# A change to a kernel

A Trainium2 kernel in Tile for eight cores. Each change is traced through the code before it is run; then its result is given, and at the end why.

## The inputs

From the reference program:

~~~python
kernel_name = 'mk_adaln_d1_jaxref_r8_f899e5'
~~~

The reference program's inputs, by name, type and shape, before any split over the cores:

~~~text
L0_attn_x: bfloat16 [8, 512, 128]
L0_attn_w_qkv: bfloat16 [384, 128]
L0_attn_w_swiglu: bfloat16 [256, 128]
L0_attn_w_out: bfloat16 [128, 128]
L0_ffn_gate_w: bfloat16 [16, 128]
L0_ffn_w1: bfloat16 [16, 128, 512]
L0_ffn_w2: bfloat16 [16, 512, 128]
L0_c: bfloat16 [8, 128]
L0_wmod: bfloat16 [128, 768]
~~~

## The kernel

This version passes the check below.

~~~python
import concourse.bass as bass
from concourse import mybir
from concourse.libnrt import PhysicalAddress
from concourse.replica_groups import get_dma_mask_from_physical, logical_to_physical_core_id
F32 = mybir.dt.float32
F32R = mybir.dt.float32r
BF = mybir.dt.bfloat16
I32 = mybir.dt.int32
I16 = mybir.dt.int16
ACT = mybir.ActivationFunctionType
OP = mybir.AluOpType
ET = mybir.EngineType
AX = mybir.AxisListType
RMS_EPS = 1.1920929e-07
LN_EPS = 1e-5
NE = 16
NG = 8
CAP = 320.0
PAD = 64.0
Z = 32
ORDER = [7, 1, 2, 3, 4, 5, 6, 0]
HS = [slice(0, 256), slice(256, 512)]
HP = [slice(0, 320), slice(320, 512)]
def input_shard_spec():
    return {
        "L0_attn_x": (("core_a", "core_b", "hbm"), None, None),
        "L0_c": (("core_a", "core_b", "hbm"), None),
    }
def kernel(tc, ins, outs):
    nc = tc.nc
    engines = {ET.PE, ET.Activation, ET.DVE, ET.Pool, ET.SP}
    with tc.tile_pool(name="s", bufs=1) as sp, tc.manual_schedule(engines=engines):
        k = {}
        with psum(tc, "p1") as pp:
            attention_and_routing(tc, nc, sp, pp, ins, k)
        with psum(tc, "p2") as pp:
            experts(tc, nc, sp, pp, k)
        with psum(tc, "p3") as pp:
            combine(tc, nc, sp, pp, k)
        gather(tc, nc, outs[0], k)
def psum(tc, name):
    return tc.tile_pool(name=name, bufs=1, space=bass.MemoryType.PSUM, reuse_waits="tile")
def bank(pp, tag, dt=F32, shape=(128, 512)):
    t = pp.tile([128, 2048 // mybir.dt.size(dt)], dt, name=tag, tag=tag)
    n = 1
    for d in shape[1:]:
        n *= d
    ap = t[:, 0:n]
    return ap.rearrange("p (a b) -> p a b", a=shape[1]) if len(shape) == 3 else ap
def ebank(pp, dt, shape):
    t = pp.tile([128, 512], dt, name="E", tag="E", bufs=2)
    n = shape[-1] * (shape[1] if len(shape) == 3 else 1)
    return t[:, 0:n].rearrange("p (a b) -> p a b", a=shape[1]) if len(shape) == 3 else t[:, 0:n]
def over_e(ap2):
    return ap2.rearrange("p (j o) -> p j o", o=1).broadcast_to([128, 4, NE])
def over_j(ap2):
    return ap2.rearrange("p (o e) -> p o e", o=1).broadcast_to([128, 4, NE])
def attention_and_routing(tc, nc, sp, pp, ins, K):
    V, S, G, T = nc.vector, nc.scalar, nc.gpsimd, nc.tensor
    x = ins["L0_attn_x"]
    def st(shape, dt, name):
        K[name] = sp.tile(shape, dt, name=name)
        return K[name]
    def ps(i, dt=F32, shape=(128, 512)):
        return bank(pp, "b%d" % i, dt, shape)
    xt = st([128, 4, 128], BF, "xt")
    nc.sync.dma_start(out=xt[:], in_=x[0, :, :].rearrange("(p j) d -> p j d", j=4))
    ccol = st([128, 1], BF, "ccol")
    S.dma_start(out=ccol[:], in_=ins["L0_c"][0, :].rearrange("(p o) -> p o", o=1))
    wq = st([128, 3, 128], BF, "wq")
    nc.sync.dma_start(out=wq[:], in_=ins["L0_attn_w_qkv"][:, :].rearrange("(a p) d -> p a d", p=128))
    wm = st([128, 768], BF, "wm")
    S.dma_start(out=wm[:], in_=ins["L0_wmod"][:, :])
    S.preload_act_table_set("natural_log_exp_and_others")
    ws = st([128, 2, 128], BF, "ws")
    nc.sync.dma_start(out=ws[:], in_=ins["L0_attn_w_swiglu"][:, :].rearrange("(a p) d -> p a d", p=128))
    wo = st([128, 128], BF, "wo")
    nc.sync.dma_start(out=wo[:], in_=ins["L0_attn_w_out"][:, :])
    gw = st([128, 128], BF, "gw")
    V.memset(gw[:], 0.0)
    nc.sync.dma_start(out=gw[:NE, :], in_=ins["L0_ffn_gate_w"][:, :])
    w1 = st([128, NE, 512], BF, "w1")
    w2 = st([128, NE, 4, 128], BF, "w2")
    for h in range(2):
        es = slice(h * 8, h * 8 + 8)
        nc.sync.dma_start(out=w1[:, es, :], in_=ins["L0_ffn_w1"][es, :, :].rearrange("e d f -> d e f"))
        nc.sync.dma_start(
            out=w2[:, es, :, :],
            in_=ins["L0_ffn_w2"][es, :, :].rearrange("e (p c) d -> p e c d", c=4),
        )
    onesf = st([128, 128], F32, "onesf")
    G.memset(onesf[:], 1.0)
    cint = st([1, 4], I32, "cint")
    for i, c in enumerate((1, 2, 512, -1)):
        G.memset(cint[:, i:i + 1], c)
    ident = st([128, 128], F32, "ident")
    G.affine_select(out=ident[:], in_=onesf[:], pattern=[[-1, 128]], channel_multiplier=1,
                    base=0, compare_op=OP.is_equal, fill=0.0)
    cst = st([128, 4], F32, "cst")
    V.memset(cst[:, 0:1], LN_EPS)
    V.memset(cst[:, 1:2], 1e-6)
    zb = st([128, 128], BF, "zb")
    V.memset(zb[:].bitcast(F32), 0.0)
    onesr = st([128, 2], F32R, "onesr")
    V.tensor_copy(out=onesr[:], in_=onesf[:, 0:2])
    identb = st([128, 128], BF, "identb")
    V.tensor_copy(out=identb[:], in_=ident[:])
    nidentb = st([128, 128], BF, "nidentb")
    V.tensor_scalar(out=nidentb[:], in0=ident[:], scalar1=-1.0, scalar2=None, op0=OP.mult)
    trs = st([128, 7, 128], F32R, "trs")
    ob = onesf[:].rearrange("p (o b) -> p o b", o=1)
    G.affine_select(out=trs[:, 0:3, :], in_=ob.broadcast_to([128, 3, 128]), pattern=[[0, 3], [1, 128]],
                    channel_multiplier=-1, base=0, compare_op=OP.is_gt, fill=0.0)
    G.affine_select(out=trs[:, 3:7, :], in_=ob.broadcast_to([128, 4, 128]), pattern=[[0, 4], [1, 128]],
                    channel_multiplier=-1, base=0, compare_op=OP.is_ge, fill=0.0)
    trsv = trs[:].rearrange("p a b -> p (a b)")
    ones128 = st([128, 128], F32, "ones128")
    G.memset(ones128[:], 1.0 / 128)
    RX = st([128, 144], F32R, "RX")
    G.tensor_copy(out=RX[:, 0:128], in_=ident[:])
    iot_i = st([128, 512], I32, "iot_i")
    G.iota(iot_i[:], pattern=[[1, 512]], base=0, channel_multiplier=0)
    iot16 = st([128, 512], I16, "iot16")
    G.tensor_copy(out=iot16[:], in_=iot_i[:])
    iotf = st([128, NE], F32, "iotf")
    G.tensor_copy(out=iotf[:], in_=iot_i[:, 0:NE])
    iop_i = st([128, 4], I32, "iop_i")
    G.iota(iop_i[:], pattern=[[128, 4]], base=0, channel_multiplier=1)
    iop = st([128, 4], F32, "iop")
    G.tensor_copy(out=iop[:], in_=iop_i[:])
    trisb = st([128, 128], BF, "trisb")
    G.tensor_copy(out=trisb[:], in_=trs[:, 0, :].bitcast(F32))
    onesb = st([128, 128], BF, "onesb")
    G.memset(onesb[:], 1.0)
    ones1r = st([1, 128], F32R, "ones1r")
    G.tensor_copy(out=ones1r[:], in_=onesf[0:1, :])
    why = "counts are clamped to the buffer sizes"
    def regs(eng_t, src, lo=0, hi=512):
        _, v = nc.values_load_multi_w_load_instructions(
            src, engines=[eng_t], min_val=lo, max_val=hi, skip_runtime_bounds_check_because=why)
        return v
    def warm(i, n):
        d = ps(i)
        for _ in range(n):
            T.matmul(d[:, 0:128], lhsT=zb[:], rhs=zb[:], start=True, stop=True)
    t1, _, _, tm1 = regs(ET.PE, cint[:], -1)
    warm(7, 16)
    xTp = ps(3, BF)
    for j in range(4):
        T.transpose(xTp[:, j * 128:(j + 1) * 128], xt[:, j, :], identb[:])
    cf = st([128, 6], F32, "cf")
    sc2 = st([128, 2], BF, "sc2")
    bs = st([128, 4, 6], F32, "bs")
    mv = st([128, 4, 2], F32, "mv")
    V.bn_stats(out=bs[:, 0, :], in_=xt[:, 0, :])
    V.tensor_scalar(out=cf[:, 0:1], in0=ccol[:], scalar1=-80.0, scalar2=None, op0=OP.max)
    for j in range(1, 4):
        V.bn_stats(out=bs[:, j, :], in_=xt[:, j, :])
    for j in range(4):
        V.bn_aggr(out=mv[:, j, :], in_=bs[:, j, :])
    xT = st([128, 512], F32R, "xT")
    S.activation(cf[:, 1:2], cf[:, 0:1], ACT.Exp, scale=-1.0)
    S.activation(cf[:, 2:3], cf[:, 1:2], ACT.Ln, bias=onesf[:, 0:1])
    S.activation(xT[:, HS[0]], xTp[:, HS[0]], ACT.Copy)
    S.activation(cf[:, 3:4], cf[:, 2:3], ACT.Exp, scale=-1.0)
    ls = st([128, 4], F32, "ls")
    S.activation(ls[:], mv[:, :, 1], ACT.Ln, bias=cst[:, 0:1])
    rstd = st([128, 4], F32, "rstd")
    S.activation(rstd[:], ls[:], ACT.Exp, scale=-0.5)
    V.tensor_tensor(out=sc2[:, 0:1], in0=ccol[:], in1=cf[:, 3:4], op=OP.mult)
    V.tensor_tensor(out=cf[:, 4:5], in0=ccol[:], in1=cf[:, 3:4], op=OP.mult)
    V.tensor_tensor(out=sc2[:, 1:2], in0=cf[:, 4:5], in1=sc2[:, 0:1], op=OP.subtract)
    xn = st([128, 4, 128], F32, "xn")
    nb1 = st([128, 4], F32, "nb1")
    V.scalar_tensor_tensor(out=nb1[:], in0=mv[:, :, 0], scalar=-1.0, in1=rstd[:], op0=OP.mult, op1=OP.mult)
    def xnorm(j):
        V.tensor_scalar(out=xn[:, j, :], in0=xt[:, j, :], scalar1=mv[:, j, 0:1], scalar2=rstd[:, j:j + 1],
                        op0=OP.subtract, op1=OP.mult)
    xnorm(0)
    G.tensor_scalar(out=xn[:, 2, :], in0=xt[:, 2, :], scalar1=mv[:, 2, 0:1], scalar2=rstd[:, 2:3],
                    op0=OP.subtract, op1=OP.mult)
    xnorm(1)
    S.activation(xn[:, 3, :], xt[:, 3, :], ACT.Identity, scale=rstd[:, 3:4], bias=nb1[:, 3:4])
    ohp = st([128, 4, 128], BF, "ohp")
    G.memset(ohp[:], 0.0)
    hp = st([128, 1024 + Z], BF, "hp")
    G.memset(hp[:].bitcast(F32), 0.0)
    eo = st([128, 1024], BF, "eo")
    G.memset(eo[:].bitcast(F32), 0.0)
    el = st([128, 512], BF, "el")
    G.memset(el[:].bitcast(F32), 0.0)
    er = st([128, 512], BF, "er")
    G.memset(er[:].bitcast(F32), 0.0)
    for i in range(4):
        eg = st([128, 1024], BF, "eg%d" % i)
        G.memset(eg[:].bitcast(F32), 0.0)
    ctab = st([128, 16], F32, "ctab")
    G.memset(ctab[:, 0:8], 1.0)
    G.memset(ctab[:, 8:16], 0.0)
    cmask = st([128, 8], F32, "cmask")
    pidv = G.partition_id()
    G.tensor_copy(out=cmask[:], in_=ctab[:, bass.ds(8 - pidv, 8)])
    allf = st([128, 8, 512], BF, "allf")
    G.memset(allf[:].bitcast(F32), 0.0)
    warm(7, 4)
    pw = ps(0, shape=(128, 3, 128))
    for a in range(3):
        T.matmul(pw[:, a, :], lhsT=wq[:, a, :], rhs=identb[:] if a else nidentb[:], start=True, stop=True)
    warm(7, 6)
    pw2 = ps(2, BF, (128, 3, 128))
    for a in range(2):
        T.transpose(pw2[:, a, :], ws[:, a, :], identb[:])
    warm(7, 1)
    pm = ps(1, shape=(128, 6, 2))
    for i in range(6):
        T.matmul(pm[:, i, :], lhsT=wm[:, i * 128:(i + 1) * 128], rhs=sc2[:], start=True, stop=True)
    T.transpose(pw2[:, 2, :], gw[:], identb[:])
    ph = [ps(4, shape=(128, 256)), ps(5, shape=(128, 256))]
    for j in (0, 1, 3, 2):
        T.transpose(ph[j // 2][:, (j % 2) * 128:(j % 2) * 128 + 128], xn[:, j, :], ident[:])
    warm(7, 6)
    a1, a2, a512, am1 = regs(ET.Activation, cint[:], -1)
    wqT = st([128, 3, 128], F32R, "wqT")
    S.activation(wqT[:], pw, ACT.Copy)
    mod = st([128, 6], F32, "mod")
    V.tensor_reduce(out=mod[:], in_=pm, axis=AX.X, op=OP.add)
    mca = st([128, 2], F32, "mca")
    V.tensor_scalar(out=mca[:], in0=mod[:, 1:5:3], scalar1=1.0, scalar2=None, op0=OP.add)
    sbr = st([128, 2], F32R, "sbr")
    G.tensor_copy(out=sbr[:], in_=mod[:, 3:4].broadcast_to([128, 2]))
    V.tensor_copy(out=xT[:, HS[1]], in_=xTp[:, HS[1]])
    hT = st([128, 512], F32R, "hT")
    S.activation(hT[:, HS[0]], ph[0], ACT.Identity, scale=mca[:, 0:1], bias=mod[:, 0:1])
    V.tensor_scalar(out=hT[:, HS[1]], in0=ph[1], scalar1=mca[:, 0:1], scalar2=mod[:, 0:1], op0=OP.mult, op1=OP.add)
    hsq = st([128, 512], F32R, "hsq")
    S.activation(hsq[:, HS[0]], hT[:, HS[0]].bitcast(F32), ACT.Square)
    V.tensor_tensor(out=hsq[:, HS[1]], in0=hT[:, HS[1]].bitcast(F32), in1=hT[:, HS[1]].bitcast(F32), op=OP.mult)
    pq = [ps(6), ps(7), ps(0), ps(1)]
    def qkv(j, a):
        return pq[j][:, a * 128:(a + 1) * 128]
    for j in range(4):
        T.matmul(pq[j][:, 0:384], lhsT=hT[:, j * 128:(j + 1) * 128],
                 rhs=wqT[:].rearrange("p a d -> p (a d)"), start=True, stop=True)
    pmh = ps(4, shape=(128, 4, 2))
    for j in range(4):
        T.matmul(pmh[:, j, :], lhsT=hsq[:, j * 128:(j + 1) * 128], rhs=onesr[:], start=True, stop=True)
    warm(3, 6)
    gsg = st([128, 2], F32, "gsg")
    gab = st([128, 2], F32, "gab")
    gg = st([128, 2], F32, "gg")
    g1 = st([128, 32], F32, "g1")
    ssk = st([128, 4], F32, "ssk")
    scr = st([128, 128], F32, "scr")
    for j in range(4):
        S.activation(scr[:], qkv(j, 1), ACT.Square, accum_out=ssk[:, j:j + 1])
    wsT = st([128, 2, 128], F32R, "wsT")
    qs = st([128, 4, 6], F32, "qs")
    qv = st([128, 4, 2], F32, "qv")
    sa = st([128, 12], F32, "sa")
    em = st([128, 4], F32, "em")
    sl = st([128, 12], F32, "sl")
    scl = st([128, 12], F32, "scl")
    V.tensor_scalar(out=gsg[:], in0=mod[:, 2:6:3], scalar1=0.0, scalar2=2.0, op0=OP.is_ge, op1=OP.mult)
    V.scalar_tensor_tensor(out=gab[:], in0=mod[:, 2:6:3], scalar=-1.0, in1=mod[:, 2:6:3], op0=OP.mult, op1=OP.max)
    V.bn_stats(out=qs[:, 0, :], in_=qkv(0, 0))
    V.tensor_scalar(out=gab[:], in0=gab[:], scalar1=0.25, scalar2=None, op0=OP.max)
    V.bn_stats(out=qs[:, 1, :], in_=qkv(1, 0))
    V.tensor_scalar(out=em[:], in0=pmh[:, :, 0], scalar1=RMS_EPS / 128, scalar2=RMS_EPS * RMS_EPS, op0=OP.mult, op1=OP.add)
    V.tensor_scalar(out=sa[:, 2:6], in0=pmh[:, :, 0], scalar1=1.0 / 128, scalar2=RMS_EPS, op0=OP.mult, op1=OP.add)
    V.scalar_tensor_tensor(out=sa[:, 0:2], in0=ssk[:, 0:2], scalar=1.0 / 128, in1=em[:, 0:2], op0=OP.mult, op1=OP.add)
    V.scalar_tensor_tensor(out=gg[:], in0=gsg[:], scalar=-1.0, in1=gab[:], op0=OP.add, op1=OP.mult)
    V.bn_stats(out=qs[:, 2, :], in_=qkv(2, 0))
    V.scalar_tensor_tensor(out=sa[:, 6:8], in0=ssk[:, 2:4], scalar=1.0 / 128, in1=em[:, 2:4], op0=OP.mult, op1=OP.add)
    V.bn_stats(out=qs[:, 3, :], in_=qkv(3, 0))
    def ln_exp(a, b, between=None):
        S.activation(sl[:, a:b], sa[:, a:b], ACT.Ln)
        if between:
            between()
        S.activation(scl[:, a:b], sl[:, a:b], ACT.Exp, scale=-0.5)
    w = st([128, 4, 128], F32R, "w")
    def exp_k(j):
        c = j if j < 2 else 4 + j
        S.activation(w[:, j, :], qkv(j, 1), ACT.Exp, scale=scl[:, c:c + 1])
    ln_exp(0, 6)
    ln_exp(6, 8, lambda: exp_k(0))
    for j in range(4):
        V.bn_aggr(out=qv[:, j, :], in_=qs[:, j, :])
    qm = st([128, 4], F32, "qm")
    V.tensor_tensor(out=qm[:], in0=qv[:, :, 0], in1=qv[:, :, 0], op=OP.mult)
    V.tensor_scalar(out=g1[:, 0:16], in0=pw2[:, 2, 0:NE], scalar1=mca[:, 1:2], scalar2=None, op0=OP.mult)
    V.tensor_tensor(out=qm[:], in0=qm[:], in1=qv[:, :, 1], op=OP.add)
    V.tensor_scalar(out=g1[:, 16:32], in0=pw2[:, 2, 0:NE], scalar1=mod[:, 3:4], scalar2=128.0, op0=OP.mult, op1=OP.mult)
    V.tensor_tensor(out=sa[:, 8:12], in0=qm[:], in1=em[:], op=OP.add)
    kv = st([128, 4, 128], F32R, "kv")
    eq = st([128, 4, 128], F32, "eq")
    wof = st([128, 128], F32, "wof")
    RH = st([128, 144], F32R, "RH")
    RG = st([128, 144], F32R, "RG")
    Gp = st([128, NE], F32, "Gp")
    lbias = st([128, NE], F32, "lbias")
    pcw = ps(5)
    pckv = ps(4)
    def cums(dst, src, j):
        T.matmul(dst, lhsT=src[:, j, :], rhs=trsv[:, (3 - j) * 128:(3 - j) * 128 + 512], start=j == 0, stop=j == 3)
    def mul_kv(j):
        V.scalar_tensor_tensor(out=kv[:, j, :], in0=qkv(j, 2), scalar=scl[:, 2 + j:3 + j],
                               in1=w[:, j, :].bitcast(F32), op0=OP.mult, op1=OP.mult)
    cw = st([128, 512], F32, "cw")
    den = st([128, 512], F32, "den")
    peq = [ps(6, shape=(128, 256)), ps(7, shape=(128, 256))]
    pg1 = ps(3, shape=(128, 32))
    def den_half(i):
        a = HS[i]
        V.scalar_tensor_tensor(out=den[:, a], in0=peq[i], scalar=1.0, in1=cw[:, a], op0=OP.add, op1=OP.mult)
    exp_k(1)
    exp_k(2)
    ln_exp(8, 12, lambda: exp_k(3))
    for j in range(4):
        mul_kv(j)
        cums(pcw, w, j)
    for j in range(4):
        S.activation(eq[:, j, :], qkv(j, 0), ACT.Exp, scale=scl[:, 8 + j:9 + j])
    S.activation(wsT[:], pw2[:, 0:2, :], ACT.Copy)
    for j in range(4):
        T.transpose(peq[j // 2][:, 128 * (j % 2):128 * (j % 2) + 128], eq[:, j, :], ident[:])
        if j == 0:
            T.matmul(pg1, lhsT=ones128[:], rhs=g1[:], start=True, stop=True)
        if j == 1:
            cums(pckv, kv, 0)
    cums(pckv, kv, 1)
    cums(pckv, kv, 2)
    cums(pckv, kv, 3)
    for a in HS:
        V.tensor_scalar(out=cw[:, a], in0=pcw[:, a], scalar1=1e-6, scalar2=None, op0=OP.add)
    den_half(0)
    V.tensor_tensor(out=Gp[:], in0=g1[:, 0:16], in1=pg1[:, 0:16], op=OP.subtract)
    den_half(1)
    V.tensor_copy(out=lbias[:], in_=pg1[:, 16:32])
    G.tensor_scalar(out=wof[:], in0=wo[:], scalar1=gg[:, 0:1], scalar2=None, op0=OP.mult)
    G.tensor_scalar(out=RH[:, 0:128], in0=ident[:], scalar1=gg[:, 0:1], scalar2=None, op0=OP.mult)
    G.tensor_copy(out=RX[:, 128:144], in_=Gp[:])
    G.tensor_scalar(out=RH[:, 128:144], in0=Gp[:], scalar1=gg[:, 0:1], scalar2=None, op0=OP.mult)
    for i in range(2):
        gl = st([128, 4, 512], BF, "gl%d" % i)
        G.memset(gl[:].rearrange("p a b -> p (a b)").bitcast(F32), 0.0)
    lnd = st([128, 512], F32, "lnd")
    rden = st([128, 512], F32, "rden")
    yT = st([128, 512], F32R, "yT")
    sg = st([128, 512], F32, "sg")
    gT = st([128, 512], F32R, "gT")
    for i, a in enumerate(HS):
        S.activation(lnd[:, a], den[:, a], ACT.Ln)
    S.activation(rden[:], lnd[:], ACT.Exp, scale=-1.0)
    S.preload_act_table_set("silu_and_others")
    px = [ps(0, shape=(128, 2, 144)), ps(1, shape=(128, 2, 144))]
    def add_px(t, r, first):
        for j in range(4):
            T.matmul(px[j // 2][:, j % 2, :], lhsT=t[:, j * 128:(j + 1) * 128], rhs=r[:],
                     start=first and j % 2 == 0, stop=False, skip_group_check=True)
    pwo = ps(2, shape=(128, 272))
    T.transpose(pwo[:, 0:128], wof[:], ident[:])
    T.matmul(pwo[:, 144:272], lhsT=mca[:, 1:2].broadcast_to([128, 128]), rhs=ident[:], start=True, stop=True)
    T.matmul(pwo[:, 128:144], lhsT=wof[:], rhs=Gp[:], start=True, stop=True)
    add_px(xT, RX, True)
    pg = [ps(6, shape=(128, 256)), ps(7, shape=(128, 256))]
    pu = [ps(3, shape=(128, 256)), ps(5, shape=(128, 256))]
    for i, a in enumerate(HS):
        V.tensor_tensor(out=yT[:, a], in0=pckv[:, a], in1=rden[:, a], op=OP.mult)
        T.matmul(pg[i], lhsT=wsT[:, 1, :], rhs=yT[:, a], start=True, stop=True)
        T.matmul(pu[i], lhsT=wsT[:, 0, :], rhs=yT[:, a], start=True, stop=True)
    add_px(hT, RH, False)
    warm(4, 6)
    V.tensor_copy(out=RG[:], in_=pwo[:, 0:144])
    mcB = st([128, 128], F32, "mcB")
    V.tensor_copy(out=mcB[:], in_=pwo[:, 144:272])
    for i, a in enumerate(HS):
        S.activation(sg[:, a], pg[i], ACT.Silu)
        V.tensor_tensor(out=gT[:, a], in0=pu[i], in1=sg[:, a], op=OP.mult)
        for j in (2 * i, 2 * i + 1):
            T.matmul(px[i][:, j % 2, :], lhsT=gT[:, j * 128:(j + 1) * 128], rhs=RG[:], start=False, stop=True,
                     skip_group_check=True)
    S.preload_act_table_set("natural_log_exp_and_others")
    warm(2, 30)
    x1 = st([128, 4, 128], F32, "x1")
    bs2 = st([128, 4, 6], F32, "bs2")
    mv2 = st([128, 4, 2], F32, "mv2")
    ls2 = st([128, 4], F32, "ls2")
    rs2 = st([128, 4], F32, "rs2")
    lg = st([128, 4, NE], F32, "lg")
    m8 = st([128, 4, 8], F32, "m8")
    ix = st([128, 4, 8], mybir.dt.uint32, "ix")
    nb = st([128, 4], F32, "nb")
    xnf = st([128, 4, 128], F32, "xnf")
    xnb = st([128, 4, 128], BF, "xnb")
    for js in ((0, 1), (2, 3)):
        sl2 = slice(js[0], js[1] + 1)
        for j in js:
            V.bn_stats(out=bs2[:, j, :], in_=px[j // 2][:, j % 2, 0:128])
        for j in js:
            V.bn_aggr(out=mv2[:, j, :], in_=bs2[:, j, :])
        S.activation(ls2[:, sl2], mv2[:, sl2, 1], ACT.Ln, bias=cst[:, 0:1])
        S.activation(rs2[:, sl2], ls2[:, sl2], ACT.Exp, scale=-0.5)
    for js in ((0, 1), (2, 3)):
        sl2 = slice(js[0], js[1] + 1)
        for j in js:
            V.scalar_tensor_tensor(out=lg[:, j, :], in0=px[j // 2][:, j % 2, 128:144], scalar=rs2[:, j:j + 1],
                                   in1=lbias[:], op0=OP.mult, op1=OP.add)
        V.scalar_tensor_tensor(out=nb[:, sl2], in0=mv2[:, sl2, 0], scalar=-1.0, in1=rs2[:, sl2],
                               op0=OP.mult, op1=OP.mult)
        for j in js:
            V.max(out=m8[:, j, :], in_=lg[:, j, :])
        for j in js:
            V.max_index(out=ix[:, j, :], in_max=m8[:, j, :], in_values=lg[:, j, :])
            S.activation(xnf[:, j, :], px[j // 2][:, j % 2, 0:128], ACT.Identity, scale=rs2[:, j:j + 1],
                         bias=nb[:, j:j + 1])
            G.tensor_tensor(out=xnb[:, j, :], in0=xnf[:, j, :], in1=mcB[:], op=OP.mult)
    for a in range(2):
        S.activation(x1[:, a * 2:a * 2 + 2, :], px[a][:, :, 0:128], ACT.Copy)
    oh = ohp[:, :, 0:NE]
    gt = st([128, 4, NE], BF, "gt")
    V.tensor_tensor(out=oh, in0=over_j(iotf[:]), in1=over_e(ix[:, :, 0]), op=OP.is_equal)
    V.tensor_tensor(out=gt[:], in0=over_j(iotf[:]), in1=over_e(ix[:, :, 0]), op=OP.is_gt)
    zl = st([128, 4, NE], F32, "zl")
    V.tensor_tensor(out=zl[:], in0=lg[:], in1=over_e(m8[:, :, 0]), op=OP.subtract)
    ez = st([128, 4, NE], F32, "ez")
    S.activation(ez[:], zl[:], ACT.Exp)
    phd = [ps(6, shape=(128, 320)), ps(7, shape=(128, 192))]
    for h in range(2):
        T.matmul(phd[h], lhsT=RX[:, 0:128], rhs=sbr[:, 0:1].broadcast_to([128, 320 - 128 * h]), start=True, stop=False,
                 skip_group_check=True)
    pr = ps(2, shape=(128, 4, NE))
    for j in range(4):
        T.matmul(pr, lhsT=trisb[:], rhs=over_j(ohp[:, j, 0:NE]), start=j == 0, stop=False, skip_group_check=True)
    for s in range(1, 4):
        T.matmul(pr[:, s:4, :], lhsT=identb[:], rhs=ohp[:, 0:4 - s, 0:NE], start=False, stop=False,
                 skip_group_check=True)
    for j in range(4):
        T.matmul(pr, lhsT=onesb[:], rhs=over_j(gt[:, j, :]), start=False, stop=j == 3, skip_group_check=True)
    pc = ps(3, shape=(128, 48))
    for j in range(4):
        T.matmul(pc[:, 0:16], lhsT=onesb[:], rhs=ohp[:, j, 0:NE], start=j == 0, stop=j == 3)
    for j in range(4):
        T.matmul(pc[:, 16:32], lhsT=onesb[:], rhs=gt[:, j, :], start=j == 0, stop=j == 3)
    for j in range(4):
        T.matmul(pc[:, 32:46], lhsT=onesb[:], rhs=ohp[:, j, 0:14], start=j == 0, stop=j == 3)
    for j in range(4):
        T.matmul(pc[:, 46:48], lhsT=onesb[:], rhs=ohp[:, j, 15:13:-1], start=j == 0, stop=j == 3)
    tmp = st([128, 4, NE], F32, "tmp")
    slot = st([128, 4], F32R, "slot")
    def rank(j):
        with nc.allow_low_precision(reason="slots are whole numbers below 512"):
            V.tensor_tensor_reduce(out=tmp[:, j, :], in0=pr[:, j, :], in1=ohp[:, j, 0:NE], scale=1.0, scalar=0.0,
                                   op0=OP.mult, op1=OP.add, accum_out=slot[:, j:j + 1])
    rows = st([128, 48], F32, "rows")
    psr = ps(5)
    def slot_row(j):
        T.matmul(psr[:, j * 128:(j + 1) * 128], lhsT=slot[:, j:j + 1].broadcast_to([128, 128]), rhs=RX[:, 0:128],
                 start=True, stop=True)
    M = [st([128, 512], BF, "M%d" % j) for j in range(4)]
    def onehot(j):
        V.tensor_scalar(out=M[j][:], in0=iot16[:], scalar1=slot[:, j:j + 1].bitcast(F32), scalar2=None, op0=OP.is_equal)
    def place(j):
        for h in range(2):
            T.matmul(phd[h], lhsT=xnb[:, j, :], rhs=M[j][:, HP[h]], start=False, stop=j == 3, skip_group_check=True)
    S.activation(rows[:], pc, ACT.Copy)
    S.preload_act_table_set("gelu_apprx_tanh_and_others")
    rank(0)
    rank(1)
    slot_row(0)
    slot_row(1)
    onehot(0)
    place(0)
    rank(2)
    onehot(1)
    place(1)
    rank(3)
    onehot(2)
    place(2)
    onehot(3)
    place(3)
    slot_row(2)
    slot_row(3)
    vN = st([1, 24], I32, "vN")
    vZ = st([1, 2], I32, "vZ")
    vS = st([1, 8], I32, "vS")
    vD = st([1, 16], I32, "vD")
    ra = st([1, 2, 8], F32, "ra")
    ce, co, be = rows[0:1, 32:48:2], rows[0:1, 33:48:2], rows[0:1, 16:32:2]
    G.tensor_scalar(out=ra[:, 0, 1:7], in0=rows[0:1, 34:46:2], scalar1=0.0, scalar2=float(Z), op0=OP.is_equal, op1=OP.mult)
    G.tensor_scalar(out=ra[:, 0, 0:1], in0=rows[0:1, 18:19], scalar1=0.0, scalar2=float(Z), op0=OP.is_equal, op1=OP.mult)
    G.tensor_scalar(out=ra[:, 0, 7:8], in0=rows[0:1, 30:31], scalar1=512.0, scalar2=float(Z), op0=OP.is_equal, op1=OP.mult)
    G.tensor_scalar(out=vZ[:], in0=rows[0:1, 32:47:14], scalar1=0.0, scalar2=None, op0=OP.is_equal)
    vz = regs(ET.Pool, vZ[:], 0, 1)
    def pick(name, e):
        for i, wx in ((1, w1[:]), (2, w2[:].rearrange("p e c d -> p e (c d)"))):
            t = st([128, 1, 512], BF, "%s%d" % (name, i))
            G.tensor_copy(out=t[:], in_=wx[:, bass.ds(e, 1), :])
    pick("wr", 15 - vz[1])
    V.tensor_tensor(out=ra[:, 1, :], in0=ce, in1=ra[:, 0, :], op=OP.add)
    V.scalar_tensor_tensor(out=vS[:], in0=be, scalar=float(Z), in1=ra[:, 0, :], op0=OP.add, op1=OP.subtract)
    V.scalar_tensor_tensor(out=vN[:, 16:24], in0=co, scalar=CAP, in1=ra[:, 1, :], op0=OP.min, op1=OP.add)
    V.tensor_scalar(out=vN[:, 0:8], in0=ra[:, 1, :], scalar1=1.0, scalar2=CAP, op0=OP.max, op1=OP.min)
    V.tensor_scalar(out=vN[:, 8:16], in0=vN[:, 16:24], scalar1=PAD, scalar2=None, op0=OP.max)
    srow = st([128, 512], I16, "srow")
    nv = regs(ET.PE, vN[:, 0:16], 1)
    def pe_shapes(rs):
        T.move_shape([T.shape_register(r) for r in rs],
                     [[(t1 if r < 16 else tm1, nv[r if r < 16 else r - 16]), (t1, t1), (t1, t1), (t1, t1)] for r in rs])
    K["pe_shapes"] = pe_shapes
    pe_shapes((7, 15, 23, 31))
    S.activation(hp[:, Z:Z + 320], phd[0], ACT.Copy)
    S.activation(srow[:], psr, ACT.Copy)
    av = regs(ET.Activation, vN[:, 16:24], 1)
    wide = ((a512, a2), (a1, a1), (a1, a1))
    flat = ((a1, a1), (a1, a1), (a1, a1))
    for rs in ((7, 31, 1, 2), (3, 4, 5, 6), (0, 9, 10, 11), (12, 13, 14, 8)):
        S.move_shape([S.shape_register(r) for r in rs],
                     [[(am1 if r == 31 else a1, av[r % 8]), *(wide if r < 8 else flat)] for r in rs])
    S.move_shape([S.shape_register(15)], [[(a1, av[7]), *flat]])
    V.tensor_copy(out=hp[:, Z + 320:Z + 512], in_=phd[1])
    K["src"] = regs(ET.DVE, vS[:])
    gb7 = st([128, 1], F32, "gb7")
    ev = st([128, 8, NE], F32, "ev")
    with tc.collective(replica_groups=[list(range(8))], shared_outs=[ev[:]], sems=1) as cc:
        (recv,) = cc.sems
        cc.remote_dma_broadcast_einops(ev[:], rows[:, 0:16], remote_sem=recv, repeat="R p f -> S p R f")
        cc.wait_inc(recv, 16, acquire=[ev[:]])
    gm = st([128, 8, NE], F32, "gm")
    K["gate_counts"] = lambda: V.tensor_tensor(out=gm[:], in0=ev[:], in1=cmask[:].rearrange("p (b o) -> p b o", o=1).broadcast_to([128, 8, NE]),
                    op=OP.mult)
    for g in ORDER[1:3]:
        dispatch_copy(nc.vector, K, st, g)
    V.tensor_copy(out=vD[:, 0:8], in_=be)
    V.tensor_copy(out=vD[:, 8:16], in_=ra[:, 0, :])
    V.tensor_scalar(out=gb7[:], in0=rows[:, 30:31], scalar1=512.0, scalar2=gg[:, 1:2], op0=OP.is_lt, op1=OP.mult)
    for g in ORDER[3:5]:
        dispatch_copy(nc.vector, K, st, g)
    dz = regs(ET.DVE, vD[:])
    K["dst"], K["z"] = dz[0:8], dz[8:16]
    K["src"] = regs(ET.Pool, vS[:])
    for g in ORDER[5:]:
        dispatch_copy(nc.gpsimd, K, st, g)
    pick("wl", vz[0])
def dispatch_copy(eng, K, st, g):
    hb = st([128, 512], BF, "hb%d" % g)
    eng.tensor_copy(out=hb[:], in_=K["hp"][:, bass.ds(K["src"][g], 512)])
PICKED = {0: "wl", 15: "wr"}
def members(g):
    return ((14, 15), (15, 7)) if g == 7 else ((2 * g + 1, 8 + g), (2 * g, g))
def experts(tc, nc, sp, pp, K):
    V, S, G, T = nc.vector, nc.scalar, nc.gpsimd, nc.tensor
    w1, w2, gg, oh = K["w1"], K["w2"], K["gg"], K["ohp"][:, :, 0:NE]
    def st(shape, dt, name):
        K[name] = sp.tile(shape, dt, name=name)
        return K[name]
    def mm1(g):
        hb = K["hb%d" % g][:] if g < 7 else K["hp"][:, Z + 511:Z - 1:-1]
        gl = K["gl%d" % (ORDER.index(g) % 2)]
        for half in range(2):
            pg = pp.tile([128, 2, 512], F32, name="H", tag="H", bufs=3)
            for c in range(2):
                fc = half * 2 + c
                for e, r in members(g):
                    sr = T.shape_register(r)
                    wx = K[PICKED[e] + "1"][:, 0, fc::4] if e in PICKED else w1[:, e, fc::4]
                    T.matmul(pg[:, c, :].shape_from_register(sr), lhsT=wx,
                             rhs=hb.shape_from_register(T.shape_register(r + 16) if g == 7 else sr), start=True, stop=True,
                             skip_group_check=True)
            sr = S.shape_register(g)
            S.activation(gl[:, half * 2:half * 2 + 2, :].shape_from_register(sr), pg[:].shape_from_register(sr),
                         ACT.Gelu_apprx_tanh)
        return gl
    def mm2(g, gl):
        pe = pp.tile([128, 512], F32, name="E", tag="E", bufs=2)
        for e, r in members(g):
            sr = T.shape_register(r)
            for fc in range(4):
                wx = K[PICKED[e] + "2"][:, 0, fc * 128:fc * 128 + 128] if e in PICKED else w2[:, e, fc, :]
                T.matmul(pe[:].shape_from_register(sr), lhsT=wx,
                         rhs=gl[:, fc, :].shape_from_register(sr), start=fc == 0, stop=fc == 3,
                         skip_group_check=True)
        return pe
    def evict(g, pe):
        sr = S.shape_register(8 + g)
        if not g:
            S.activation(K["el"][:].shape_from_register(sr), pe[:].shape_from_register(sr), ACT.Copy, scale=gg[:, 1:2])
            return
        if g == 7:
            S.activation(K["er"][:, 511::-1].shape_from_register(S.shape_register(31)), pe[:].shape_from_register(sr), ACT.Copy,
                         scale=K["gb7"][:, 0:1])
            return
        eg = K["eg%d" % (3 if g == 6 else g % 3)]
        S.activation(eg[:, 0:512].shape_from_register(sr), pe[:].shape_from_register(sr), ACT.Copy)
        V.tensor_scalar(out=K["eo"][:, bass.ds(K["dst"][g], 512)], in0=eg[:, bass.ds(K["z"][g], 512)],
                        scalar1=gg[:, 1:2], scalar2=None, op0=OP.mult)
    Mt = [st([128, 512], BF, "Mt%d" % c) for c in range(4)]
    sm = st([128, 4], F32, "sm")
    gr = st([128, NE], F32, "gr")
    thr = st([128, NE], F32, "thr")
    tt = st([128, 4, NE], F32, "tt")
    tht = st([128, 4], F32, "tht")
    keep = st([128, 4], F32, "keep")
    wt = st([128, 4], F32, "wt")
    def rowhot(c, eng):
        eng.tensor_scalar(out=Mt[c][:], in0=K["srow"][:], scalar1=K["iop"][:, c:c + 1], scalar2=None, op0=OP.is_equal)
    rowhot(3, G)
    def side(i):
        if i < 3:
            rowhot(i, V)
        if i == 0:
            V.tensor_reduce(out=sm[:], in_=K["ez"][:], axis=AX.X, op=OP.add)
            V.reciprocal(out=sm[:], in_=sm[:])
        if i == 3:
            K["gate_counts"]()
        if i == 4:
            V.tensor_reduce(out=gr[:], in_=K["gm"][:].rearrange("p b e -> p e b"), axis=AX.X, op=OP.add)
        if i == 5:
            V.scalar_tensor_tensor(out=thr[:], in0=K["rows"][:, 16:32], scalar=CAP, in1=gr[:], op0=OP.add, op1=OP.subtract)
        if i == 6:
            V.tensor_tensor(out=tt[:], in0=oh, in1=over_j(thr[:]), op=OP.mult)
        if i == 7:
            V.tensor_reduce(out=tht[:], in_=tt[:], axis=AX.X, op=OP.add)
            V.tensor_tensor(out=keep[:], in0=K["slot"][:].bitcast(F32), in1=tht[:], op=OP.is_lt)
            V.tensor_tensor(out=wt[:], in0=sm[:], in1=keep[:], op=OP.mult)
    prev = mm1(ORDER[0])
    K["pe_shapes"]((1, 9, 2, 10))
    for i, g in enumerate(ORDER):
        nxt = mm1(ORDER[i + 1]) if i + 1 < NG else None
        if i == 0:
            for rs in ((3, 11, 4, 12), (5, 13, 6, 14), (0, 8)):
                K["pe_shapes"](rs)
        pe = mm2(g, prev)
        side(i)
        evict(g, pe)
        prev = nxt
def combine(tc, nc, sp, pp, K):
    V, S, T = nc.vector, nc.scalar, nc.tensor
    pt = [bank(pp, "t%d" % c, F32, (128, 128)) for c in range(4)]
    py = [bank(pp, "y%d" % j, F32, (128, 128)) for j in range(4)]
    eot = sp.tile([128, 4, 128], BF, name="eot")
    for e in ("er", "eo", "el"):
        for c in range(4):
            T.matmul(pt[c], lhsT=K[e][:, c * 128:(c + 1) * 128], rhs=K["identb"][:], start=e == "er", stop=e == "el",
                     skip_group_check=True)
    for c in range(4):
        if c % 2:
            S.activation(eot[:, c, :], pt[c], ACT.Copy)
        else:
            V.tensor_copy(out=eot[:, c, :], in_=pt[c])
    for j in range(4):
        for c in (0, 1, 3, 2):
            T.matmul(py[j], lhsT=K["Mt%d" % c][:, j * 128:(j + 1) * 128], rhs=eot[:, c, :], start=c == 0, stop=c == 2,
                     skip_group_check=True)
    fin = sp.tile([128, 4, 128], BF, name="fin")
    for j in range(4):
        V.scalar_tensor_tensor(out=fin[:, j, :], in0=py[j], scalar=K["wt"][:, j:j + 1], in1=K["x1"][:, j, :],
                               op0=OP.mult, op1=OP.add)
    K["fin"] = fin
def gather(tc, nc, out, K):
    allf, fin = K["allf"], K["fin"]
    outv = out[:, :, :].rearrange("b (p j) d -> p b (j d)", j=4)
    finv = fin[:].rearrange("p j d -> p (j d)")
    with tc.collective(replica_groups=[list(range(8))], shared_outs=[allf[:]], sems=7) as cc:
        for arm in tc.SwitchCoreId([ET.Pool, ET.SP, ET.Activation], n=128):
            rank = arm.logical % 8
            phys = [logical_to_physical_core_id(arm.logical - rank + r) for r in range(8)]
            to = phys[0]
            pa = PhysicalAddress.from_phys(to)
            if not rank:
                nc.scalar.dma_start(out=outv[:, 0, :], in_=finv)
                cc.wait_entry_barrier(synchronizes=[])
                for r in nearest_first(phys):
                    n = get_dma_mask_from_physical(phys[r], to).bit_count()
                    cc.wait_inc(cc.sems[r - 1], 2 * n, acquire=[allf[:, r, :]])
                    q = nc.sync if (phys[r] ^ to) & 1 else nc.scalar
                    q.dma_start(out=outv[:, r, :], in_=allf[:, r, :])
            else:
                for a in HS:
                    cc.remote_dma(allf[:, rank, a], finv[:, a], remote_sem=cc.sems[rank - 1], pid=pa.pnc,
                                  routing_id=pa.rid, dma_engine_mask=get_dma_mask_from_physical(int(arm) % 128, to))
def nearest_first(phys):
    def key(r):
        d = (phys[r] // 2 - phys[0] // 2) % 4
        odd = (phys[r] ^ phys[0]) & 1
        return min(d, 4 - d), d == (3 if odd else 1)
    return sorted(range(1, 8), key=key)
~~~

## The check

Each version is built for the chip and then run in the instruction-level simulator with its race detector on. The run must end, and the outputs must be finite and agree with the reference within bounds. A version can fail by a data race, a semaphore race, a deadlock, NaN or inf, wrong values, a read of memory that it has not written, or a refusal by the build. The simulator fills memory that was never written with NaN and refuses most reads of bytes that still belong to an earlier tile. Tile gives a tile its slot at its first write; tiles of one tag take their slots in the order in which the code first writes them, while other ready work may be reordered; a deadlock over slots is found when the kernel is built.

## Change 1, to the kernel above

~~~diff
--- before.py
+++ after.py
@@ -176,10 +176,10 @@
     def xnorm(j):
         V.tensor_scalar(out=xn[:, j, :], in0=xt[:, j, :], scalar1=mv[:, j, 0:1], scalar2=rstd[:, j:j + 1],
                         op0=OP.subtract, op1=OP.mult)
+    mod = st([128, 6], F32, "mod")
     xnorm(0)
     G.tensor_scalar(out=xn[:, 2, :], in0=xt[:, 2, :], scalar1=mv[:, 2, 0:1], scalar2=rstd[:, 2:3],
                     op0=OP.subtract, op1=OP.mult)
-    xnorm(1)
     S.activation(xn[:, 3, :], xt[:, 3, :], ACT.Identity, scale=rstd[:, 3:4], bias=nb1[:, 3:4])
     ohp = st([128, 4, 128], BF, "ohp")
     G.memset(ohp[:], 0.0)
@@ -206,24 +206,23 @@
     pw = ps(0, shape=(128, 3, 128))
     for a in range(3):
         T.matmul(pw[:, a, :], lhsT=wq[:, a, :], rhs=identb[:] if a else nidentb[:], start=True, stop=True)
-    warm(7, 6)
+    warm(7, 4)
+    pm = ps(1, shape=(128, 6, 2))
+    for i in range(6):
+        T.matmul(pm[:, i, :], lhsT=wm[:, i * 128:(i + 1) * 128], rhs=sc2[:], start=True, stop=True)
+    V.tensor_reduce(out=mod[:], in_=pm, axis=AX.X, op=OP.add)
+    xnorm(1)
     pw2 = ps(2, BF, (128, 3, 128))
     for a in range(2):
         T.transpose(pw2[:, a, :], ws[:, a, :], identb[:])
-    warm(7, 1)
-    pm = ps(1, shape=(128, 6, 2))
-    for i in range(6):
-        T.matmul(pm[:, i, :], lhsT=wm[:, i * 128:(i + 1) * 128], rhs=sc2[:], start=True, stop=True)
-    T.transpose(pw2[:, 2, :], gw[:], identb[:])
     ph = [ps(4, shape=(128, 256)), ps(5, shape=(128, 256))]
     for j in (0, 1, 3, 2):
         T.transpose(ph[j // 2][:, (j % 2) * 128:(j % 2) * 128 + 128], xn[:, j, :], ident[:])
+    T.transpose(pw2[:, 2, :], gw[:], identb[:])
     warm(7, 6)
     a1, a2, a512, am1 = regs(ET.Activation, cint[:], -1)
     wqT = st([128, 3, 128], F32R, "wqT")
     S.activation(wqT[:], pw, ACT.Copy)
-    mod = st([128, 6], F32, "mod")
-    V.tensor_reduce(out=mod[:], in_=pm, axis=AX.X, op=OP.add)
     mca = st([128, 2], F32, "mca")
     V.tensor_scalar(out=mca[:], in0=mod[:, 1:5:3], scalar1=1.0, scalar2=None, op0=OP.add)
     sbr = st([128, 2], F32R, "sbr")
@@ -350,7 +349,8 @@
     gT = st([128, 512], F32R, "gT")
     for i, a in enumerate(HS):
         S.activation(lnd[:, a], den[:, a], ACT.Ln)
-    S.activation(rden[:], lnd[:], ACT.Exp, scale=-1.0)
+    for i, a in enumerate(HS):
+        S.activation(rden[:, a], lnd[:, a], ACT.Exp, scale=-1.0)
     S.preload_act_table_set("silu_and_others")
     px = [ps(0, shape=(128, 2, 144)), ps(1, shape=(128, 2, 144))]
     def add_px(t, r, first):
~~~

### Trace

1. The hunks in order.
   - Hunk 1: `mod = st([128, 6], F32, "mod")` moves up before `xnorm(0)`, and `xnorm(1)` leaves its place after the Pool `xn[:, 2, :]`. SBUF tiles `mod` and `xn`.
   - Hunk 2: `warm(7, 6)` becomes `warm(7, 4)`. The six `pm` matmuls (tag b1), the reduce into `mod` and `xnorm(1)` now precede `pw2` (tag b2). `warm(7, 1)` goes, the `gw` transpose into `pw2[:, 2, :]` moves behind the four `ph` transposes (b4, b5), and the old `mod` lines go.
   - Hunk 3: the one `rden` Exp of 512 columns becomes two, over `HS[0]` and `HS[1]`.

2. Names and first writes. `mod` keeps one `st` call and one name, so the pool neither grows nor holds a second tile. Its first write is `V.tensor_reduce(out=mod[:], in_=pm, ...)`, six fp32 per partition from `[128, 6, 2]`. The readers `mca`, `sbr`, the `hT` bias, `gsg` and `g1` are all written later in the code. `xnorm` is defined and `pm` is bound before their uses. One PSUM input and an SBUF output suit VectorE, and the instruction itself is unchanged.

3. Can the Vector queue now block in a cycle? Its order becomes `sc2` columns, `nb1`, `xnorm(0)`, reduce, `xnorm(1)`. The reduce waits for all six `pm` matmuls. On the PE queue, what precedes `pm` is `warm(7,16)` on `zb`, four `xTp` transposes on `xt` and `identb`, `warm(7,4)`, three `pw` matmuls on `wq`, `identb` and `nidentb`, then `warm(7,4)`. The `pm` matmuls add `wm` and `sc2`.
   - `zb`, `identb`, `nidentb` and `sc2` come from Vector instructions ahead of the reduce, while `wq`, `wm` and `xt` come from early DMAs.
   - The first PE instruction needing `xn[:, 1, :]` is the second `ph` transpose, j = 1, behind `pm`. The chain therefore runs PE `pm`, Vector reduce, Vector `xnorm(1)`, PE transpose, with no edge backwards.

4. Could a slot wait close that cycle instead? `pm` is the first b1 tile of p1, `pw` the first b0, `pw2` the first b2, and `ph` the first b4 and b5. The repeated b7 tiles hold only PE writes by `warm`, so their turnover needs no other engine. Next on b1 is `pq[3] = ps(1)`, which waits for the reduce, issued earlier on Vector. Next on b0 is `pq[2]`, waiting for the Scalar `wqT` copy, which needs only `pw`. Neither wait depends on a later PE instruction.

5. Is `xn` fully written before its transposes? For j = 0, `xnorm(0)`; for j = 1, the moved `xnorm(1)`, still above the `ph` loop in the code; for j = 3, Scalar `Identity`; for j = 2, Pool. Each slice has one writer traced before its reader, so the read-after-write edge exists for all four.

6. The moved `gw` transpose writes `pw2[:, 2, :]`, bf16 slots 256 to 383 of bank b2. Does it disturb `pw2[:, 0:2, :]`? The PSUM page of the Trainium skill says such a transpose clears bits, not data, and overwrites its own words. Its run is 128 long and starts at byte 512, so every pair fills an aligned word, and nothing accumulates here. Its readers, `V.tensor_scalar(out=g1[:, 0:16], in0=pw2[:, 2, 0:NE]` and the next `g1` line, come much later, as does the Scalar `wsT` read of the same bank.

7. Bank conflicts: the reduce reads b1 while PE proceeds to b2, b4 and b5, and later b6, b7 and b0, before re-entering b1 under the slot wait. Each tag fills a whole 2 KiB bank, so these are different banks. Fewer `warm` calls remove only results that nobody reads.

8. Hunk 3 by hand: both Ln trips write `lnd` columns 0–255 and 256–511; the Exps read the same halves and write `rden` 0–255 and 256–511. Each `yT[:, a]` reads exactly its half. The Exps still sit before `S.preload_act_table_set("silu_and_others")`, so the Exp/Ln set is active. A Scalar read-after-write of `lnd` remains a tracked dependency.

9. Order of first writes changes b0, b2, b1 to b0, b1, b2. If that moves tags among banks, p2's H and E tiles would wait for other p1 tiles. All p1 readers, such as `rows`, `hp`, `srow`, `rank` and `x1`, are issued before `experts`, so such waits end.

10. No fault is found. The riskiest access is the reduce placed before `xnorm(1)` on Vector; it is closed by `sc2` being complete before `xnorm(0)` and by `pm` standing before the `ph` transposes on PE. Arithmetic is unchanged. The forecast is a pass.

Verdict before the run: it passes the check (chance of passing: 96 in 100).

### Result

The version passed the check.

## Why change 1 passed

A near version produced NaN or inf:

~~~text
concourse.bass_interp.WorkerFailure: Worker process crashed during simulation: 1 (exit code 1), 2 (exit code 1), 3 (exit code 1), 4 (exit code 1), 5 (exit code 1), 6 (exit code 1), 7 (exit code 1), 8 (exit code 1)
Worker 1 raised bass_rust.NonfiniteError: b4_281 has 16384 nan elements, 50%
(The other workers' errors are in this exception's `raised`, and on stderr.)
~~~

From that version to this one:

~~~diff
--- before.py
+++ after.py
@@ -211,4 +211,6 @@
     for i in range(6):
         T.matmul(pm[:, i, :], lhsT=wm[:, i * 128:(i + 1) * 128], rhs=sc2[:], start=True, stop=True)
+    V.tensor_reduce(out=mod[:], in_=pm, axis=AX.X, op=OP.add)
+    xnorm(1)
     pw2 = ps(2, BF, (128, 3, 128))
     for a in range(2):
@@ -222,6 +224,4 @@
     wqT = st([128, 3, 128], F32R, "wqT")
     S.activation(wqT[:], pw, ACT.Copy)
-    V.tensor_reduce(out=mod[:], in_=pm, axis=AX.X, op=OP.add)
-    xnorm(1)
     mca = st([128, 2], F32, "mca")
     V.tensor_scalar(out=mca[:], in0=mod[:, 1:5:3], scalar1=1.0, scalar2=None, op0=OP.add)
~~~

The change carries `xnorm(1)` a long way down, past the Scalar write of `xn[:, 3, :]`, so the easiest break is a reader of `xn[:, 1, :]` standing above its writer. The reader is the `ph` loop, `for j in (0, 1, 3, 2)`, whose j = 1 trip transposes `xn[:, 1, :]` into `ph[0]` columns 128 to 255. The line `xnorm(1)`, directly after `V.tensor_reduce(out=mod[:], in_=pm, ...)` and above `pw2`, keeps the write ahead of that read in the code, so the transpose depends on it.

The near version has the reduce and `xnorm(1)` after the `wqT` copy, below the loop. No earlier write of `xn[:, 1, :]` exists there, so the transpose takes bytes never written, which the simulator fills with NaN. The message agrees: the first tile of tag b4 holds `ph[0]`, a view of 128 × 256 = 32768 elements, and 16384, 50% of that view, is exactly one 128 × 128 block. It does not name the block; j = 1 is the only trip whose source is unwritten.

The rule comes from the code with the stated NaN fill: a dependency runs from an earlier write to a later read in code order. In the kernel before the change, `xnorm(1)` stood right after the Pool instruction on `xn[:, 2, :]`. The moved reduce also stays ahead of every `mod` reader.

On a chip. No chip run of this version is shown, and a pass in the simulator leaves that open.

The trace in hindsight. The forecast was right. Step 5 decided it: it placed `xnorm(1)` "still above the `ph` loop", the very order the near version loses. Step 10 instead named the reduce before `xnorm(1)` as riskiest, though step 3 had shown that edge runs forward only. Two statements are incomplete: step 2's list of `mod` readers omits `gab`, which is also written later in the code, and step 3's "what precedes `pm` is `warm(7,16)`" omits the earlier `t1, _, _, tm1 = regs(ET.PE, cint[:], -1)`, which needs the Pool memsets of `cint`; no cycle follows. The other counts recount correctly: byte 512, slots 256 to 383, `rden` halves of 256. Step 9's doubt on bank order rested on unprinted allocation; the pass settles it for this build.

To carry over. When a producer of one slice is moved later among unrolled instructions, find the first reader of that exact slice and check that the producer still stands above it in the code.
